# A change to a kernel

A Trainium2 kernel in raw Bass. Each change is traced through the code before it is run; then its result is given, and at the end why.

## The inputs

From the reference program:

~~~python
kernel_name = 'mk_vit_tower_cls_d1_tok_img768_r4_0d3323'
~~~

The reference program's inputs, by name, type and shape:

~~~text
x: float32 [16, 128, 128, 3]
cls_tok: float32 [1, 1, 192]
L0_tok_W: float32 [768, 192]
L0_tok_b: float32 [192]
L0_attn_w_qkv: float32 [192, 768]
L0_attn_temp: float32 [12, 1]
L0_attn_w_out: float32 [768, 192]
L0_attn_b_out: float32 [192]
L0_ffn_ln1_g: float32 [192]
L0_ffn_ln1_b: float32 [192]
L0_ffn_W1: float32 [768, 192]
L0_ffn_b1: float32 [768]
L0_ffn_ln2_g: float32 [768]
L0_ffn_ln2_b: float32 [768]
L0_ffn_W2: float32 [192, 768]
L0_ffn_b2: float32 [192]
L0_ffn_sparsity: float32 []
~~~

## The kernel

This version passes the check below. Parts that the changes do not touch are left out, as marked.

~~~python
from contextlib import ExitStack
import numpy as np
import concourse.bass as bass
from concourse import mybir
from concourse.alu_op_type import AluOpType as ALU
ACT = mybir.ActivationFunctionType
AX = mybir.AxisListType
F32 = mybir.dt.float32
BF16 = mybir.dt.bfloat16
I32 = mybir.dt.int32
F16 = mybir.dt.float16
U16 = mybir.dt.uint16
P = 128
BATCH = 16
PATCHES = 64
SEQ = PATCHES + 1
D = 192
HALF = D // 2
HID = 768
C = HID // P
HEADS = 12
IPT = P // PATCHES
TILES = BATCH // IPT
EPS = 1e-5
N_W = HID * D
WCOLS = N_W // P
HI_ROUNDS = 15
LO_ROUNDS = 16
ROUNDS = HI_ROUNDS + LO_ROUNDS
# ... lines 30 to 38 stand in the diff
LAST_ROUNDS = len(ATTN_PLAN) - 1
PROJECT_0 = 2
# ... lines 41 to 44 left out
def vit_block(nc, x_t, cls_tok, tok_w, rows3, w_qkv, temp_cols, w_out, ln1_gb, w1_flat, w1_t, b1,
              ln2_gb, w2_t, sparsity, head_cols, rows_ident, out):
    ctx = ExitStack()
    with ctx:
        def sb(name, shape, dt=F32):
            return ctx.enter_context(nc.sbuf_tensor(name, shape, dt))
        def pb(name, shape, dt=F32):
            return ctx.enter_context(nc.psum_tensor(name, shape, dt))
        def sem(name):
            return ctx.enter_context(nc.semaphore(name))
# ... lines 55 to 65 left out
        ri_sb = sb("ri_sb", [P, C + 1, P])
        hrows_sb = ri_sb[:, 0:C, :]
# ... lines 68 to 75 stand in the diff
        hn = sb("hn", [P, 2, D])
        hT_all = sb("hT_all", [HALF, 2, TILES * P + 1])
# ... lines 78 to 91 left out
        sp = sb("sp", [P, 2, 2])
# ... lines 93 to 111 left out
        w1t_sb = sb("w1t_sb", [HALF, 2, HID])
        w1neg = sb("w1neg", [HALF, 2, HID], BF16)
# ... lines 114 to 120 stand in the diff
        cg = sb("cg", [P, D])
# ... lines 122 to 127 left out
        gsum = sb("gsum", [P, 2, P + BATCH])
# ... lines 129 to 156 stand in the diff
        ps_l = pb("ps_l", [P, 512])
        ps_o = pb("ps_o", [P, 512])
        ps_t = pb("ps_t", [P, 512])
# ... lines 160 to 171 stand in the diff
        b1_in = sem("b1_in")
        ffn_in = sem("ffn_in")
        memsets = sem("memsets")
        ones_set = sem("ones_set")
# ... lines 176 to 227 left out
        ms_step = sem("ms_step")
        fin_step = sem("fin_step")
        stored = [sem("stored_even"), sem("stored_odd")]
        abs_done = sem("abs_done")
        halves_ready = sem("halves_ready")
        q_step = sem("q_step")
        cand_ready = sem("cand_ready")
        mask_ready = sem("mask_ready")
        part_done = sem("part_done")
# ... lines 237 to 243 stand in the diff
        next_ready = sem("next_ready")
        next_all = sem("next_all")
        tern_step = sem("tern_step")
        scale_ready = sem("scale_ready")
        gb_ready = sem("gb_ready")
        w2g_ready = sem("w2g_ready")
        bet_ready = sem("bet_ready")
# ... lines 251 to 257 stand in the diff
        NJ = len(JOBS)
        starts = [EARLY + TILES + sum(map(len, ATTN_PLAN[:i])) for i in range(len(ATTN_PLAN))]
        rounds_of = {i: {place: starts[i] + k for k, place in enumerate(places)}
                     for i, places in enumerate(ATTN_PLAN)}
        block = ctx.enter_context(nc.Block())
        def job(i):
            t, col, n = JOBS[i]
            return t, CLS_WITH if t == CLS else t, col, n, h1c[:] if t == CLS else h1[:, t, :]
# ... lines 266 to 269 left out
        def hid_half(i):
            return slice(i * HID // 2, (i + 1) * HID // 2)
        def stores_before(i, j):
            return sum(1 if t == CLS else IPT for t, _, _ in JOBS[i:j:2])
# ... lines 274 to 280 stand in the diff
            for t in range(2, TILES):
                sp.dma_start(x_sb[:, t], x_t[t]).then_inc(x_in[t], 16)
                if t == 3:
# ... lines 284 to 289 stand in the diff
            sp.wait_ge(b1_step, 5)
            for j in range(3):
                sp.dma_start(w1q[HALF + j:HALF + j + 1, 1, :], b1_parts[:, j, :]).then_inc(b1_in_w1q, 16)
            for i, (t, _, n) in enumerate(JOBS):
                sp.wait_ge(fin_step, 2 * (i + 1))
                if t == CLS:
                    sp.dma_start(out[:, 0, :], fin[0:n, i % 2, :]).then_inc(stored[i % 2], 16)
                else:
                    for b in range(IPT):
                        sp.dma_start(out[IPT * t + b, 1:SEQ, :],
                                     fin[PATCHES * b:PATCHES * (b + 1), i % 2, :]).then_inc(stored[i % 2], 16)
            for i in range(2):
                sp.wait_ge(stored[i], 16 * stores_before(i, NJ))
        def turn_bank(f):
            return ps_t if f % 2 == 0 else ps_b[:, 0, :]
        def embed_bank(t):
            return (ps_o, ps_b[:, 1, :], ps_l)[t % 3]
        def ffn_turn_bank(j):
            return ps_c if j % 2 == 0 else ps_l
        def hidden_bank(j):
            return ps_w if j % 2 == 0 else ps_b
        def contract_bank(j):
# ... lines 312 to 335 stand in the diff
                    if t == 0:
# ... lines 337 to 341 left out
                for k in ks:
                    last = nc.tensor.matmul(dst, x_sb[:, t, k, :], tokw_sb[:, k, :],
                                            start=(k == 0), stop=(k == C - 1))
                if ks[-1] == C - 1:
                    last.then_inc(tok_done, 1)
            def turn_hn(f):
# ... lines 348 to 351 left out
                for k in range(2):
                    last = nc.tensor.transpose(turn_bank(f)[0:HALF, k * P:k * P + n],
                                               hn[0:n, f % 2, k * HALF:(k + 1) * HALF], ident[0:n, 0:n])
                last.then_inc(hn_turned, 1)
            def project(t, cs):
# ... lines 357 to 364 left out
                for c in cs:
                    for k in range(2):
                        last = nc.tensor.matmul(ps_w[:, c // 3, (c % 3) * n:(c % 3 + 1) * n],
                                                wqkv_sb[:, k, c * P:(c + 1) * P], hT_all[:, k, at:at + n],
                                                start=(k == 0), stop=(k == 1))
                if cs[-1] == C - 1:
                    last.then_inc(w_done, 1)
            def logits(t):
# ... lines 373 to 377 left out
                for b in range(IPT):
                    for c in range(C):
                        j = 2 * (c % 3) + b
                        g = 32 * (c % 4)
                        last = nc.tensor.matmul(ps_l[g:g + 32, b * SEQ:(b + 1) * SEQ],
                                                invm[:, (c // 3) * 6 + j, :], wsq[:, t % 2, c // 3, j, :],
                                                start=(c < 4), stop=(c + 4 >= C), tile_position=(0, g))
                last.then_inc(logits_done, 1)
            def spread(t, cs):
# ... lines 387 to 393 left out
                for c in cs:
                    last = nc.tensor.matmul(ps_b[:, c // 3, (c % 3) * 2 * (SEQ + 1):(c % 3 + 1) * 2 * (SEQ + 1)],
                                            hrows_sb[:, c, :], pi[:, :, :].rearrange("h b n -> h (b n)"),
                                            start=True, stop=True)
                if cs[-1] == C - 1:
                    last.then_inc(spread_done, 1)
            def combine(t, cs):
# ... lines 401 to 406 left out
                for c in cs:
                    last = nc.tensor.matmul(ps_o[:, 0:D], oT[:, t % 2, c, :], wout_sb[:, c, :],
                                            start=(c == 0), stop=(c == C - 1))
                if cs[-1] == C - 1:
                    last.then_inc(out_done, 1)
            def combine_cls():
                pe.wait_ge(ocls_ready, TILES)
                pe.wait_ge(h1_ready, TILES)
                for c in range(C):
                    last = nc.tensor.matmul(ps_o[0:BATCH, 0:D], ocls[:, c, :], wout_sb[:, c, :],
                                            start=(c == 0), stop=(c == C - 1))
                last.then_inc(out_done, 1)
            def beta_row():
                pe.wait_ge(tern_step, 6)
                pe.wait_ge(bet_ready, 1)
                for c in range(C):
                    nc.tensor.matmul(ps_t[:, 0:D], bet_b[:, c, :], w2q[:, c, :], start=(c == 0), stop=(c == C - 1))
            def column_sums():
                pe.wait_ge(w2g_ready, C)
                for c in range(C):
                    last = nc.tensor.matmul(ps_t[:, D:2 * D], ones[:], w2g[:, c, 0:D],
# ... lines 428 to 438 stand in the diff
                    pe.wait_ge(gb_ready, 2)
# ... lines 440 to 446 left out
                for k in range(2):
                    at = 128 + k * width(t)
                    last = nc.tensor.transpose(bank[0:HALF, at:at + P], yn[:, t % 2, k * HALF:(k + 1) * HALF], ident)
                    if t == CLS_WITH:
                        last = nc.tensor.transpose(bank[0:HALF, at + P:at + P + BATCH],
                                                   ync[:, k * HALF:(k + 1) * HALF], ident[0:BATCH, 0:BATCH])
                last.then_inc(yn_turned, 1)
            def hidden(t):
# ... lines 455 to 467 left out
                for c in range(C):
                    if t == 0 and c == C // 2:
                        pe.wait_ge(tern_step, 4)
                    for k in range(2):
                        for j in range(3):
                            rows = HALF + 3 if k == 1 and j == 0 else HALF
                            last = nc.tensor.matmul(hidden_bank(t)[:, c // 3, (c % 3) * n:(c % 3 + 1) * n],
# ... lines 475 to 477 left out
                last.then_inc(hid_done, 1)
            def contract(i):
# ... lines 480 to 490 left out
                                     start=(c == 0), stop=(c == C - 1))
# ... lines 492 to 498 stand in the diff
                embed(1, range(3 * r, 3 * r + 3))
                total(r)
            pe.wait_ge(consts_in, 16)
            for t in range(TILES):
# ... lines 503 to 508 left out
                elif t == TILES - 1:
                    project(1, range(0, 4))
                count(EARLY + t)
                turn_hn(t)
                total(EARLY + t)
# ... lines 514 to 516 left out
            for s in range(TILES):
# ... lines 518 to 526 stand in the diff
                    project(s + 1, range(1, 2))
# ... lines 528 to 537 left out
                if s == LAST_ROUNDS + 1:
                    count(ROUNDS, both=True)
# ... lines 540 to 587 left out
        @block.scalar
# ... lines 589 to 609 stand in the diff
                if f == 0:
                    nc.scalar.copy(hT_all[:, :, P:P + 1], src[:, :, 0:1]).then_inc(hT_ready, 1)
                else:
                    at = (f - 1) * P + (f > 1)
                    nc.scalar.copy(hT_all[:, :, at:at + P], src).then_inc(hT_ready, 1)
            def w_parts(t):
                if t == 0:
                    for b in range(IPT):
                        src = ps_w[:, :, 0:3 * (P + 1)].rearrange("p k (c n) -> p k c n", n=P + 1)
                        yield (src[:, :, :, b * PATCHES:(b + 1) * PATCHES],
                               lambda buf, b=b: buf[:, 0].rearrange("p k (c b) n -> p k c b n", b=IPT)
                               [:, :, :, b, 0:PATCHES])
                else:
                    yield (ps_w[:, :, 0:3 * P].rearrange("p k (j n) -> p k j n", n=PATCHES),
                           lambda buf: buf[:, t % 2, :, :, 0:PATCHES])
            def square_w(t):
# ... lines 626 to 629 left out
                for src, at in w_parts(t):
                    last = nc.scalar.activation(at(wsq), src, ACT.Square)
                last.then_inc(wsq_ready, 1)
            def copy_w(t):
                if t >= 2:
                    act.wait_ge(wp_ready, t - 1)
                for src, at in w_parts(t):
                    last = nc.scalar.copy(at(w_s), src)
                last.then_inc(w_copied, 1)
            def exps(t):
                act.wait_ge(nmx_ready, t + 1)
                for b in range(IPT):
                    nc.scalar.activation(ex[:, b, :], ps_l[:, b * SEQ:(b + 1) * SEQ], ACT.Exp, bias=nmx[:, b:b + 1],
                                         accum_out=sm[:, b:b + 1]).then_inc(exp_done, 1)
            def scale_pi(t):
# ... lines 645 to 647 left out
                for b in range(IPT):
                    nc.scalar.activation(pi[:, b, 0:SEQ], ex[:, b, :], ACT.Copy, scale=rsm[:, b:b + 1],
                                         accum_out=sp[:, 0, b:b + 1]).then_inc(pi_scaled, 1)
            def spread_beta():
                act.wait_ge(gb_ready, 2)
                nc.scalar.copy(bet_b[:], gb2_s[:, 1, :].unsqueeze(2).to_broadcast([P, C, P])).then_inc(bet_ready, 1)
            def take_yT(t):
# ... lines 655 to 660 left out
                for k in range(2):
                    src = ffn_turn_bank(t)[0:HALF, 128 + k * n:128 + (k + 1) * n]
                    nc.scalar.activation(yT[:, t % 2, k, 0:n], src, ACT.Identity,
                                         scale=gb1_s[:, 0, k:k + 1], bias=gb1_s[:, 1, k:k + 1]).then_inc(yT_ready, 1)
                act.wait_ge(yT_ready, 2 * t + 2)
                nc.scalar.copy(y_parts[0:HALF, t % 2, 0, :, 0:n], yT[:, t % 2, :, 0:n]).then_inc(y_first, 1)
# ... lines 667 to 678 left out
            def gamma_w2():
                act.wait_ge(gb_ready, 2)
                act.wait_ge(tern_step, 6)
                for c in range(C):
# ... lines 683 to 707 stand in the diff
                                   [:, :, :, P]).then_inc(wcls_copied, 1)
# ... lines 709 to 749 left out
        def _(pool):
# ... lines 751 to 841 left out
            def add_crow(i):
# ... lines 843 to 848 left out
                nc.gpsimd.tensor_tensor(h, h, crow[0:n, :], ALU.add).then_inc(crow_in_h1, 1)
# ... lines 850 to 874 left out
        @block.vector
# ... lines 876 to 892 stand in the diff
            def q_op(ins):
                steps[0] += 1
                ins.then_inc(q_step, 1)
                dve.wait_ge(q_step, steps[0])
            def col(i):
                return qs[:, i:i + 1]
            q_op(nc.vector.tensor_scalar(col(0), q_sb[:], float(N_W - 1), None, ALU.mult))
            q_op(nc.vector.tensor_scalar(col(1), col(0), ROUND_MAGIC, None, ALU.add))
            q_op(nc.vector.tensor_scalar(col(1), col(1), ROUND_MAGIC, None, ALU.subtract))
# ... lines 902 to 968 stand in the diff
                if f >= 1:
# ... lines 970 to 975 left out
            def take_tok(t):
                dve.wait_ge(tok_done, t + 1)
                src = embed_bank(t)[:, 0:D]
                nc.vector.tensor_tensor(h0[:, t, :], src, tokb_sb, ALU.add).then_inc(h0_ready, 1)
            def norm_front(f):
# ... lines 981 to 986 left out
                nc.vector.tensor_scalar(hn[0:n, i, :], src, mv0[0:n, i, 0:1], rs0[0:n, i, 1:2],
                                        ALU.subtract, ALU.mult).then_inc(hn_ready, 1)
            def temp_cols_in():
                dve.wait_ge(attn_in, 16 * N_ATTN)
                nc.vector.tensor_tensor(tcols[:], hcols_sb[:], temp_rows_sb[:], ALU.mult).then_inc(tcols_ready, 1)
# ... lines 992 to 1003 left out
            def place_norms(t):
# ... lines 1005 to 1009 left out
                nc.vector.tensor_tensor(invm[:, :, :].rearrange("p (c b) h -> p c b h", b=IPT),
                                        tcols[:, :, :].unsqueeze(2).to_broadcast([P, C, IPT, 32]),
                                        inv[:, 1, :].rearrange("p (c b) -> p c b", b=IPT).unsqueeze(3)
                                        .to_broadcast([P, C, IPT, 32]), ALU.mult).then_inc(invm_ready, 1)
# ... lines 1014 to 1020 left out
            def sum_guard(t):
                dve.wait_ge(pi_scaled, 2 * (t + 1))
                nc.vector.tensor_scalar(sp[:, 1, :], sp[:, 0, :], 1e-8, None, ALU.add).then_inc(sp_ready, 1)
            def invert_sum(t):
                dve.wait_ge(sp_ready, t + 1)
                nc.vector.reciprocal(pi[:, :, SEQ], sp[:, 1, :]).then_inc(pi_ready, 1)
# ... lines 1027 to 1051 left out
            def take_out(t):
# ... lines 1053 to 1056 left out
                nc.vector.tensor_tensor(h1[:, t, :] if t < TILES else h1c[:], ps_o[0:n, 0:D], src, ALU.add)\
# ... lines 1058 to 1061 left out
                nc.vector.bn_stats(st1[0:n, t % 2, :], h1[:, t, :] if t < TILES else h1c[:]).then_inc(st1_step, 1)
            def aggr_mid(t):
# ... lines 1064 to 1120 stand in the diff
            def below(m, n=P):
                return sel[0:n, 11, m:m + 1]
# ... lines 1123 to 1129 stand in the diff
            def ternary_1(half):
                dve.wait_ge(tern_step, 2 * half + 1)
                cols = hid_half(half)
                nc.vector.scalar_tensor_tensor(w1q[0:HALF, :, cols], w1t_sb[:, :, cols], above(0, HALF),
                                               w1neg[:, :, cols], ALU.is_gt, ALU.subtract).then_inc(tern_step, 1)
            def ternary_2():
                nc.vector.tensor_scalar(w2neg, w2f_sb[:], below(1), None, ALU.is_lt).then_inc(tern_step, 1)
                dve.wait_ge(tern_step, 5)
                nc.vector.scalar_tensor_tensor(w2q, w2f_sb[:], above(1), w2neg,
                                               ALU.is_gt, ALU.subtract).then_inc(tern_step, 1)
            def scale_gb():
                dve.wait_ge(scale_ready, 1)
                dve.wait_ge(ffn_in, 16 * N_FFN)
                nc.vector.tensor_scalar(gb1_s[:], ln1gb_sb[:], w_scale[0:HALF, 0:1], None, ALU.mult)\
                    .then_inc(gb_ready, 1)
                nc.vector.tensor_scalar(gb2_s[:], ln2gb_sb[:], w_scale[:, 1:2], None, ALU.mult).then_inc(gb_ready, 1)
            def common_rows():
                dve.wait_ge(rows_done, 1)
                nc.vector.tensor_tensor(crow[:], ps_t[:, 0:D], b2_sb, ALU.add).then_inc(rows_ready, 1)
                nc.vector.tensor_scalar(cg[:], ps_t[:, D:2 * D], -1.0, None, ALU.mult).then_inc(rows_ready, 1)
# ... lines 1150 to 1156 left out
            def split_y(t):
# ... lines 1158 to 1162 left out
                nc.vector.tensor_tensor(second, yT[:, t % 2, :, 0:n], first, ALU.subtract).then_inc(y_step, 1)
                dve.wait_ge(y_step, 3 * t - 1)
                nc.vector.tensor_tensor(third, y_rest[:, :, 0:n], second, ALU.subtract).then_inc(y_step, 1)
            def sum_squares(t):
# ... lines 1167 to 1170 left out
                nc.vector.tensor_reduce(gsum[:, t % 2, 0:n], glsq[:, t % 2, :, 0:n].rearrange("p c n -> p n c"),
                                        AX.X, ALU.add).then_inc(gsum_ready, 1)
# ... lines 1173 to 1179 left out
            def add_product(i):
# ... lines 1181 to 1186 left out
                nc.vector.scalar_tensor_tensor(fin[0:n, b, :], contract_bank(i)[0:n, 0:D], ms[0:n, b, 2:3], h,
                                               ALU.mult, ALU.add).then_inc(fin_step, 1)
            def take_mean_off(i):
# ... lines 1190 to 1193 left out
                nc.vector.scalar_tensor_tensor(fin[0:n, b, :], cg[0:n, :], ms[0:n, b, 3:4], fin[0:n, b, :],
                                               ALU.mult, ALU.add).then_inc(fin_step, 1)
            masks(0)
            dve.wait_ge(row_in, 32)
# ... lines 1198 to 1211 stand in the diff
                next_cand(EARLY + t)
# ... lines 1213 to 1215 left out
                next_masks(EARLY + t)
# ... lines 1217 to 1219 left out
                if t == PROJECT_0 + 1:
                    temp_cols_in()
                if t == PROJECT_0 + 3:
                    norms(0)
            for s in range(LAST_ROUNDS + 1):
                rr = rounds_of[s]
                before = rounds_of.get(s - 1, {})
                if s >= 1 and 3 not in before:
                    weigh(s - 1)
                row_max(s)
                if 3 in before:
# ... lines 1231 to 1237 stand in the diff
                    sum_guard(s)
                    invert_sum(s)
                if 0 in rr:
                    next_masks(rr[0])
# ... lines 1242 to 1247 left out
                if s >= 3:
# ... lines 1249 to 1260 stand in the diff
                invert_norms(s + 1)
                if 2 in rr:
                    next_masks(rr[2])
                place_norms(s + 1)
# ... lines 1265 to 1271 stand in the diff
                    lower_statistic()
# ... lines 1273 to 1280 left out
            sum_guard(s)
# ... lines 1282 to 1288 stand in the diff
            guard_norms(s + 1)
# ... lines 1290 to 1305 stand in the diff
            take_chosen()
# ... lines 1307 to 1362 left out
def kernel(x, cls_tok, L0_tok_W, L0_tok_b, L0_attn_w_qkv, L0_attn_temp, L0_attn_w_out, L0_attn_b_out, L0_ffn_ln1_g,
# ... lines 1364 to 1366 left out
    def chunks(a, rows):
# ... lines 1368 to 1378 left out
    ins = {
# ... lines 1380 to 1406 left out
~~~

## The check

Each version is built for the chip and then run in the instruction-level simulator with its race detector on. The run must end, and the outputs must be finite and agree with the reference within bounds. A version can fail by a data race, a semaphore race, a deadlock, NaN or inf, wrong values, a read of memory that it has not written, or a refusal by the build. The simulator fills memory that was never written with NaN and refuses most reads of bytes that still belong to an earlier tile.

## Change 1, to the kernel above

~~~diff
--- before.py
+++ after.py
@@ -30,9 +30,11 @@
 BIG = 3.0e38
 LIFT = 2.0 ** 127
 ROUND_MAGIC = 1.5 * 2.0 ** 23
-MCH = WCOLS // P
-ONES_CH = 2
+KEYS = 2 * WCOLS
+MCH = KEYS // P
+ONES_CH = 11
 ONES_COLS = ONES_CH * P
+SIGN_COLS = KEYS - ONES_COLS
 EARLY = 2
 ATTN_PLAN = [(0, 1, 2, 3), (0, 2, 3), (0, 1, 2, 3), (0, 1, 2, 3), (0, 1, 2, 3), (0, 1)]
 assert EARLY + TILES + sum(map(len, ATTN_PLAN)) == ROUNDS and len(ATTN_PLAN) == TILES - 2
@@ -68,8 +70,10 @@
         ident = ri_sb[:, C, :]
         ones = sb("ones", [P, P])
         ones_bf = sb("ones_bf", [P, P], BF16)
-        twos_bf = sb("twos_bf", [P, 2], BF16)
-        half_n = sb("half_n", [P, 2], BF16)
+        twos_bf = sb("twos_bf", [P, 2, 2], BF16)
+        to_first = sb("to_first", [P, P], BF16)
+        to_second = sb("to_second", [P, P], BF16)
+        to_own = sb("to_own", [P, P], BF16)
         neg_half = sb("neg_half", [P, 1])
         h0 = sb("h0", [P, TILES, D])
         h0c = sb("h0c", [BATCH, D])
@@ -114,7 +118,7 @@
         gb1_s = sb("gb1_s", [HALF, 2, 2])
         gb2_s = sb("gb2_s", [P, 2, C])
         w2_work = sb("w2_work", [P, 2, WCOLS])
-        hi_value = w2_work[:, :, :]
+        hi_value = w2_work[:, :, :].rearrange("p i n -> p (i n)")
         w2q, w2neg = (w2_work[:, i, :].rearrange("p (c n) -> p c n", n=D) for i in range(2))
         w2g = sb("w2g", [P, C, D + 1])
         bet_b = sb("bet_b", [P, C, P])
@@ -129,28 +133,24 @@
         mom = sb("mom", [P, 2, 2])
         ms = sb("ms", [P, 2, 4])
         fin = sb("fin", [P, 2, D])
-        w1f_sb = sb("w1f_sb", [P, WCOLS])
         w2f_sb = sb("w2f_sb", [P, C, D])
-        w2f = w2f_sb[:, :, :].rearrange("p c n -> p (c n)")
-        flat = [w1f_sb[:, :], w2f]
-        absw = sb("absw", [P, 2, WCOLS])
-        hi16 = sb("hi16", [P, 2, WCOLS], U16)
-        lo16 = sb("lo16", [P, 2, WCOLS], U16)
-        wide = sb("wide", [P, 2, WCOLS])
-        cmask = sb("cmask", [P, 2, WCOLS], BF16)
-        asum = sb("asum", [P, 2])
-        part = sb("part", [P, 4], F16)
-        signs = sb("signs", [P, WCOLS - ONES_COLS], BF16)
-        cand_off = sb("cand_off", [P, 2])
-        cand = sb("cand", [P, 2])
-        base = sb("base", [P, 2, 2])
-        rise = sb("rise", [P, 2])
+        flat = sb("flat", [P, KEYS])
+        absw = sb("absw", [P, KEYS])
+        hi16 = sb("hi16", [P, KEYS], U16)
+        lo16 = sb("lo16", [P, KEYS], U16)
+        wide = sb("wide", [P, KEYS])
+        cmask = sb("cmask", [P, KEYS], BF16)
+        asum = sb("asum", [P, 1])
+        part = sb("part", [P, 3], F16)
+        signs = sb("signs", [P, SIGN_COLS], BF16)
+        cand = sb("cand", [P, 1])
+        base = sb("base", [P, 1])
         q_sb = sb("q_sb", [P, 1])
         qs = sb("qs", [P, 12])
-        hi_f = sb("hi_f", [P, 2])
-        hi_top = sb("hi_top", [P, 2])
-        bits = sb("bits", [P, 4, 2], I32)
+        hi_top = sb("hi_top", [P, 1])
+        bits = sb("bits", [P, 3], I32)
         sel = sb("sel", [P, 12, 2])
+        s_own = bits[:, 2:3].bitcast(F32)
         w_scale = sb("w_scale", [P, 2])
         ps_w = pb("ps_w", [P, 2, 512])
         ps_b = pb("ps_b", [P, 2, 512])
@@ -160,12 +160,13 @@
         ps_c = pb("ps_c", [P, 512])
         cnt_part = ps_c[:, 0:2]
         cnt_all = ps_c[:, 4:6]
+        cnt_own = ps_c[:, 4:5]
         asum_all = ps_c[:, 8:10]
         x_in = [sem(f"x_in{t}") for t in range(TILES)]
         tokw_in = sem("tokw_in")
         consts_in = sem("consts_in")
         row_in = sem("row_in")
-        flat_in = [sem("w1_flat_in"), sem("w2_flat_in")]
+        flat_in = sem("flat_in")
         q_in = sem("q_in")
         wqkv_in = sem("wqkv_in")
         attn_in = sem("attn_in")
@@ -237,7 +238,6 @@
         part_copied = sem("part_copied")
         count_done = sem("count_done")
         base_ready = sem("base_ready")
-        rise_ready = sem("rise_ready")
         hi_value_ready = sem("hi_value_ready")
         low_step = sem("low_step")
         select_step = sem("select_step")
@@ -251,7 +251,7 @@
         rows_done = sem("rows_done")
         rows_ready = sem("rows_ready")
         N_ATTN = 3
-        N_FFN = 3
+        N_FFN = 4
         CLS = TILES
         JOBS = [(t, 0, P) for t in range(TILES)]
         JOBS.insert(CLS_WITH + 1, (CLS, P, BATCH))
@@ -274,7 +274,7 @@
         @block.sync
         def _(sp):
             sp.dma_start(x_sb[:, 0], x_t[0]).then_inc(x_in[0], 16)
-            sp.dma_start(flat[0], w1_flat).then_inc(flat_in[0], 16)
+            sp.dma_start(flat[0:PATCHES, :], w1_flat.rearrange("(p r) n -> p (r n)", r=2)).then_inc(flat_in, 16)
             sp.dma_start(x_sb[:, 1], x_t[1]).then_inc(x_in[1], 16)
             sp.dma_start(h0c[:], cls_tok.partition_broadcast(BATCH)).then_inc(row_in, 16)
             sp.dma_start(rows3_sb[:], rows3.partition_broadcast(P)).then_inc(row_in, 16)
@@ -284,6 +284,7 @@
                     sp.dma_start(wqkv_sb[:], w_qkv).then_inc(wqkv_in, 16)
             sp.dma_start(wout_sb[:], w_out).then_inc(attn_in, 16)
             sp.dma_start(w1t_sb[:], w1_t).then_inc(ffn_in, 16)
+            sp.dma_start(w2f_sb[:], w2_t).then_inc(ffn_in, 16)
             sp.dma_start(b1_rest, b1).then_inc(b1_in, 16)
             sp.dma_start(ln1gb_sb[:], ln1_gb).then_inc(ffn_in, 16)
             sp.dma_start(ln2gb_sb[:], ln2_gb).then_inc(ffn_in, 16)
@@ -312,24 +313,25 @@
             return ps_t if j % 2 == 0 else ps_o
         def cands(r):
             return r + 1 if r < HI_ROUNDS else r + 2
+        def key_scale(r):
+            return 2.0 ** (r - HI_ROUNDS if r < HI_ROUNDS else r - ROUNDS)
         @block.tensor
         def _(pe):
             def count(r, both=False):
                 pe.wait_ge(mask_ready, r + 1)
-                for m in range(2):
-                    chunks = MCH if both or m == 0 else ONES_CH
-                    for k in range(chunks):
-                        last = nc.tensor.matmul(cnt_part[:, m:m + 1], cmask[:, m, k * P:(k + 1) * P],
-                                                twos_bf[:, both:both + 1], start=(k == 0), stop=(k == chunks - 1))
+                chunks = MCH if both else ONES_CH
+                for k in range(chunks):
+                    last = nc.tensor.matmul(cnt_part, cmask[:, k * P:(k + 1) * P], twos_bf[:, int(both), :],
+                                            start=(k == 0), stop=(k == chunks - 1))
                 last.then_inc(part_done, 1)
             def total(r, both=False):
                 pe.wait_ge(part_copied, r + 1)
                 if not both:
-                    nc.tensor.matmul(cnt_all, ones_bf[:], half_n[:], start=True, stop=False)
-                    nc.tensor.matmul(cnt_all, ones_bf[:], part[:, 0:2], start=False, stop=False)
-                    last = nc.tensor.matmul(cnt_all, ones_bf[:], part[:, 2:4], start=False, stop=True)
+                    nc.tensor.matmul(cnt_own, to_own[:], part[:, 2:3], start=True, stop=False)
+                    nc.tensor.matmul(cnt_own, to_first[:], part[:, 0:1], start=False, stop=False)
+                    last = nc.tensor.matmul(cnt_own, to_second[:], part[:, 1:2], start=False, stop=True)
                 else:
-                    last = nc.tensor.matmul(cnt_all, ones_bf[:], part[:, 0:4:3], start=True, stop=True)
+                    last = nc.tensor.matmul(cnt_all, ones_bf[:], part[:, 0:2], start=True, stop=True)
                 last.then_inc(count_done, 1)
             def embed(t, ks):
                 if ks[0] == 0:
@@ -428,11 +430,9 @@
                                             start=(c == 0), stop=(c == C - 1))
                 last.then_inc(rows_done, 1)
             def spread_next():
-                pe.wait_ge(next_ready, 2)
-                for m in range(2):
-                    last = nc.tensor.transpose(ps_t[:, m * P:(m + 1) * P],
-                                               sel[:, 0, m:m + 1].to_broadcast([P, P]), ident)
-                last.then_inc(next_all, 1)
+                pe.wait_ge(next_ready, 1)
+                nc.tensor.transpose(ps_t[:, P:2 * P], s_own.to_broadcast([P, P]), ident)
+                nc.tensor.transpose(ps_t[:, 0:P], sel[:, 0, 0:1].to_broadcast([P, P]), ident).then_inc(next_all, 1)
             def turn_yn(t):
                 pe.wait_ge(yn_ready, t + 1)
                 if t == 0:
@@ -492,7 +492,7 @@
                 pe.wait_ge(gsum_ready, ht + 1)
                 nc.tensor.matmul(dst[0:n, D + 1:D + 2], gsum[:, ht % 2, at:at + n], ones[:, 0:1],
                                  start=True, stop=True).then_inc(ffn_done, 1)
-            pe.wait_ge(ones_set, 4)
+            pe.wait_ge(ones_set, 3)
             embed(0, range(C))
             for r in range(EARLY):
                 count(r)
@@ -518,9 +518,11 @@
                 rr = rounds_of.get(s, {})
                 ahead = s + 1 < TILES
                 if s == 1:
-                    pe.wait_ge(abs_done, 2)
+                    pe.wait_ge(abs_done, 1)
                     pe.wait_ge(mask_ready, rr[0] + 1)
-                    nc.tensor.matmul(asum_all, ones[:], asum[:], start=True, stop=True)
+                    for m in range(2):
+                        own = slice(m * PATCHES, (m + 1) * PATCHES)
+                        nc.tensor.matmul(asum_all[:, m:m + 1], ones[own, :], asum[own, :], start=True, stop=True)
                 if 0 in rr:
                     count(rr[0])
                 if 2 <= s < TILES - 1:
@@ -589,21 +591,21 @@
         def _(act):
             act.dma_start(tokw_sb[:], tok_w).then_inc(tokw_in, 16)
             act.dma_start(q_sb[:], sparsity.partition_broadcast(P)).then_inc(q_in, 16)
-            act.dma_start(w2f_sb[:], w2_t).then_inc(flat_in[1], 16)
+            act.dma_start(flat[PATCHES:P, :], w2_t.rearrange("(p r) c n -> p (r c n)", r=2)).then_inc(flat_in, 16)
             act.dma_start(ri_sb[:], rows_ident).then_inc(consts_in, 16)
             act.dma_start(temp_rows_sb[:], temp_cols.partition_broadcast(P)).then_inc(attn_in, 16)
             act.dma_start(hcols_sb[:], head_cols).then_inc(attn_in, 16)
             def signs_of(r):
                 act.wait_ge(cand_ready, cands(r))
                 if r == 0:
-                    act.wait_ge(halves_ready, 2)
+                    act.wait_ge(halves_ready, 1)
                 keys = hi16 if r < HI_ROUNDS else lo16
-                with nc.allow_low_precision(reason="whole numbers up to WCOLS are exact in float16"):
-                    nc.scalar.activation(signs[:], keys[:, 1, ONES_COLS:], ACT.Sign, bias=cand[:, 1:2], scale=-1.0,
-                                         accum_out=part[:, 1:2])
+                with nc.allow_low_precision(reason="whole numbers up to SIGN_COLS are exact in float16"):
+                    nc.scalar.activation(signs[:], keys[:, ONES_COLS:], ACT.Sign, bias=cand[:], scale=-key_scale(r),
+                                         accum_out=part[:, 2:3])
             def copy_part(r):
                 act.wait_ge(part_done, r + 1)
-                nc.scalar.copy(part[:, 0:4:3], cnt_part).then_inc(part_copied, 1)
+                nc.scalar.copy(part[:, 0:2], cnt_part).then_inc(part_copied, 1)
             def copy_hT(f):
                 act.wait_ge(hn_turned, f + 1)
                 src = turn_bank(f)[0:HALF, 0:2 * P].rearrange("p (k n) -> p k n", k=2)
@@ -683,25 +685,24 @@
                     nc.scalar.activation(w2g[:, c, 0:D], w2q[:, c, :], ACT.Copy, scale=gb2_s[:, 0, c:c + 1])\
                         .then_inc(w2g_ready, 1)
             def lift_hi(m):
-                act.wait_ge(halves_ready, m + 1)
-                nc.scalar.activation(hi_value[:, m, :], hi16[:, m, :], ACT.Copy, scale=65536.0)\
+                act.wait_ge(halves_ready, 1)
+                cols = slice(m * WCOLS, (m + 1) * WCOLS)
+                nc.scalar.activation(hi_value[:, cols], hi16[:, cols], ACT.Copy, scale=65536.0)\
                     .then_inc(hi_value_ready, 1)
-            def magnitudes(m):
-                nc.scalar.activation(absw[:, m, :], flat[m], ACT.Abs, accum_out=asum[:, m:m + 1]).then_inc(abs_done, 1)
+            def magnitudes():
+                nc.scalar.activation(absw[:], flat[:], ACT.Abs, accum_out=asum[:]).then_inc(abs_done, 1)
             for r in range(EARLY):
                 lift_hi(r)
                 signs_of(r)
                 copy_part(r)
-            act.wait_ge(flat_in[0], 16)
-            magnitudes(0)
             for t in range(TILES):
                 r = EARLY + t
                 signs_of(r)
                 copy_part(r)
                 copy_hT(t)
-                if t == 0:
-                    act.wait_ge(flat_in[1], 16)
-                    magnitudes(1)
+                if t == 1:
+                    act.wait_ge(flat_in, 32)
+                    magnitudes()
                 if t == PROJECT_0 + 2:
                     act.wait_ge(w_done, 1)
                     nc.scalar.copy(wcls[:], ps_w[:, :, 0:3 * (P + 1)].rearrange("p k (c n) -> p k c n", n=P + 1)
@@ -876,17 +877,19 @@
         def _(dve):
             nc.vector.memset(ones[:], 1.0).then_inc(ones_set, 1)
             nc.vector.memset(ones_bf[:], 1.0).then_inc(ones_set, 1)
-            nc.vector.memset(twos_bf[:, 0:1], 2.0)
-            nc.vector.memset(twos_bf[:, 1:2], 2.0 / LIFT).then_inc(ones_set, 1)
-            nc.vector.memset(half_n[:, 0:1], 0.0)
-            nc.vector.memset(half_n[:, 1:2], float(WCOLS - ONES_COLS)).then_inc(ones_set, 1)
-            nc.vector.memset(part[:, 2:3], 0.0)
+            nc.vector.memset(twos_bf[:], 0.0)
+            for i, v in enumerate((2.0, 2.0 / LIFT)):
+                for m in range(2):
+                    nc.vector.memset(twos_bf[m * PATCHES:(m + 1) * PATCHES, i, m:m + 1], v)
+            for t in (to_first, to_second, to_own):
+                nc.vector.memset(t[:], 0.0)
+            nc.vector.memset(to_first[:, 0:PATCHES], 1.0)
+            nc.vector.memset(to_second[:, PATCHES:P], 1.0)
+            nc.vector.memset(to_own[0:PATCHES, 0:PATCHES], 1.0)
+            nc.vector.memset(to_own[PATCHES:P, PATCHES:P], 1.0).then_inc(ones_set, 1)
             nc.vector.memset(y_parts[HALF:HALF + 3, :, 0, 1, :], 1.0).then_inc(memsets, 1)
-            nc.vector.memset(cand_off[:, 0:1], 0.5)
-            nc.vector.memset(cand_off[:, 1:2], 0.0)
             def first_cands(rounds):
-                nc.vector.memset(cand[:, 0:1], 2.0 ** (rounds - 1))
-                nc.vector.memset(cand[:, 1:2], 2.0 ** (rounds - 1) - 0.5).then_inc(cand_ready, 1)
+                nc.vector.memset(cand[:], 0.5 - 0.5 ** (rounds + 1)).then_inc(cand_ready, 1)
             first_cands(HI_ROUNDS)
             dve.wait_ge(q_in, 16)
             steps = [0]
@@ -902,67 +905,48 @@
             q_op(nc.vector.tensor_tensor(col(2), col(1), col(0), ALU.is_gt))
             q_op(nc.vector.tensor_tensor(col(2), col(1), col(2), ALU.subtract))
             q_op(nc.vector.tensor_scalar(col(4), col(2), 0.0, float(N_W - 1), ALU.max, ALU.min))
-            q_op(nc.vector.tensor_scalar(col(8), col(4), 2.0, None, ALU.mult))
+            q_op(nc.vector.tensor_scalar(col(8), col(4), 2.0, float(SIGN_COLS * PATCHES), ALU.mult, ALU.subtract))
             q_op(nc.vector.tensor_tensor(col(3), col(0), col(2), ALU.subtract))
             q_op(nc.vector.tensor_scalar(col(6), col(3), -1.0, 1.0, ALU.mult, ALU.add))
             q_op(nc.vector.tensor_scalar(col(7), col(3), 0.0, None, ALU.is_gt))
             q_op(nc.vector.tensor_tensor(col(7), col(2), col(7), ALU.add))
             q_op(nc.vector.tensor_scalar(col(5), col(7), 0.0, float(N_W - 1), ALU.max, ALU.min))
-            for m in range(2):
-                dve.wait_ge(flat_in[m], 16)
-                v = flat[m].bitcast(U16).rearrange("p (n e) -> p n e", e=2)
-                nc.vector.tensor_scalar(hi16[:, m, :], v[:, :, 1], 0x7FFF, None, ALU.bitwise_and)\
-                    .then_inc(halves_ready, 1)
-            def step(r):
-                return 2.0 ** ((HI_ROUNDS if r < HI_ROUNDS else ROUNDS) - 1 - r)
+            words = flat[:, :].bitcast(U16).rearrange("p (n e) -> p n e", e=2)
+            dve.wait_ge(flat_in, 32)
+            nc.vector.tensor_scalar(hi16[:], words[:, :, 1], 0x7FFF, None, ALU.bitwise_and).then_inc(halves_ready, 1)
             def masks(r):
                 dve.wait_ge(cand_ready, cands(r))
                 keys = hi16 if r < HI_ROUNDS else lo16
                 if r == 0:
-                    dve.wait_ge(halves_ready, 2)
-                nc.vector.tensor_scalar(cmask[:, 0, :], keys[:, 0, :], cand[:, 0:1], None, ALU.is_lt)
-                nc.vector.tensor_scalar(cmask[:, 1, 0:ONES_COLS], keys[:, 1, 0:ONES_COLS], cand[:, 1:2], None,
-                                        ALU.is_lt).then_inc(mask_ready, 1)
-                set_base(r)
-            def set_base(r):
-                nc.vector.tensor_scalar(base[:, r % 2, :], cand[:], step(r) / 2, None, ALU.subtract)\
-                    .then_inc(base_ready, 1)
-            def test(r):
+                    dve.wait_ge(halves_ready, 1)
+                nc.vector.tensor_scalar(cmask[:, 0:ONES_COLS], keys[:, 0:ONES_COLS], key_scale(r), cand[:],
+                                        ALU.mult, ALU.is_lt).then_inc(mask_ready, 1)
+                nc.vector.tensor_scalar(base[:], cand[:], 2.0, 0.5, ALU.mult, ALU.subtract).then_inc(base_ready, 1)
+            def next_cand(r):
                 dve.wait_ge(count_done, r + 1)
-                nc.vector.tensor_scalar(rise[:], cnt_all, col(8), step(r), ALU.is_le, ALU.mult)\
-                    .then_inc(rise_ready, 1)
-            def next_cand(r):
-                dve.wait_ge(rise_ready, r + 1)
                 dve.wait_ge(base_ready, r + 1)
-                nc.vector.tensor_tensor(cand[:], base[:, r % 2, :], rise[:], ALU.add).then_inc(cand_ready, 1)
+                nc.vector.scalar_tensor_tensor(cand[:], cnt_own, col(8), base[:], ALU.is_le, ALU.add)\
+                    .then_inc(cand_ready, 1)
             def next_masks(r):
                 if r == HI_ROUNDS - 1:
                     dve.wait_ge(cand_ready, cands(r) + 1)
                     low_keys()
+                if r + 1 < ROUNDS:
                     masks(r + 1)
-                elif r + 1 < ROUNDS:
-                    keys = hi16 if r + 1 < HI_ROUNDS else lo16
-                    nc.vector.tensor_scalar(cmask[:, 0, :], keys[:, 0, :], rise[:, 0:1], base[:, r % 2, 0:1],
-                                            ALU.subtract, ALU.is_lt)
-                    nc.vector.tensor_scalar(cmask[:, 1, 0:ONES_COLS], keys[:, 1, 0:ONES_COLS], rise[:, 1:2],
-                                            base[:, r % 2, 1:2], ALU.subtract, ALU.is_lt).then_inc(mask_ready, 1)
-                    dve.wait_ge(cand_ready, cands(r + 1))
-                    set_base(r + 1)
             def low_keys():
-                nc.vector.tensor_tensor(hi_f[:], cand[:], cand_off[:], ALU.subtract).then_inc(low_step, 1)
+                nc.vector.tensor_scalar(hi_top[:], cand[:], 65536.0, None, ALU.mult).then_inc(low_step, 1)
                 dve.wait_ge(low_step, 1)
-                nc.vector.tensor_scalar(hi_top[:], hi_f[:], 65536.0, None, ALU.mult).then_inc(low_step, 1)
-                dve.wait_ge(low_step, 2)
                 dve.wait_ge(hi_value_ready, 2)
                 for m in range(2):
-                    v = flat[m].bitcast(U16).rearrange("p (n e) -> p n e", e=2)
-                    nc.vector.scalar_tensor_tensor(wide[:, m, :], hi_value[:, m, :], hi_top[:, m:m + 1], v[:, :, 0],
+                    cols = slice(m * WCOLS, (m + 1) * WCOLS)
+                    nc.vector.scalar_tensor_tensor(wide[:, cols], hi_value[:, cols], hi_top[:], words[:, cols, 0],
                                                    ALU.subtract, ALU.add).then_inc(low_step, 1)
                 for m in range(2):
-                    dve.wait_ge(low_step, 3 + m)
-                    nc.vector.tensor_scalar(lo16[:, m, :], wide[:, m, :], 0.0, 65535.0, ALU.max, ALU.min)\
+                    cols = slice(m * WCOLS, (m + 1) * WCOLS)
+                    dve.wait_ge(low_step, 2 + m)
+                    nc.vector.tensor_scalar(lo16[:, cols], wide[:, cols], 0.0, 65535.0, ALU.max, ALU.min)\
                         .then_inc(low_step, 1)
-                dve.wait_ge(low_step, 6)
+                dve.wait_ge(low_step, 5)
                 first_cands(LO_ROUNDS)
             def stats_front(f):
                 n = BATCH if f == 0 else P
@@ -1064,57 +1048,52 @@
                 n = P if t < TILES else BATCH
                 dve.wait_ge(st1_step, 2 * t + 1)
                 nc.vector.bn_aggr(mv1[0:n, t, :], st1[0:n, t % 2, :]).then_inc(st1_step, 1)
-            done = [0]
-            s_lo = bits[:, 3, :].bitcast(F32)
-            def sel_op(ins):
-                done[0] += 1
-                ins.then_inc(select_step, 1)
-                dve.wait_ge(select_step, done[0])
             def lower_statistic():
+                nc.vector.tensor_copy(bits[:, 0:1], hi_top[:]).then_inc(select_step, 1)
                 dve.wait_ge(cand_ready, ROUNDS + 2)
-                sel_op(nc.vector.tensor_tensor(bits[:, 0, :], cand[:], cand_off[:], ALU.subtract))
-                sel_op(nc.vector.tensor_copy(bits[:, 1, :], hi_f[:]))
-                sel_op(nc.vector.tensor_scalar(bits[:, 2, :], bits[:, 1, :], 16, None, ALU.logical_shift_left))
-                sel_op(nc.vector.tensor_tensor(bits[:, 3, :], bits[:, 2, :], bits[:, 0, :], ALU.bitwise_or))
+                nc.vector.tensor_copy(bits[:, 1:2], cand[:]).then_inc(select_step, 1)
+                dve.wait_ge(select_step, 2)
+                nc.vector.tensor_tensor(bits[:, 2:3], bits[:, 0:1], bits[:, 1:2], ALU.bitwise_or)\
+                    .then_inc(select_step, 1)
             def low_masks():
-                dve.wait_ge(abs_done, 2)
+                dve.wait_ge(abs_done, 1)
                 dve.wait_ge(part_done, ROUNDS)
-                for m in range(2):
-                    last = nc.vector.tensor_scalar(cmask[:, m, :], absw[:, m, :], s_lo[:, m:m + 1], LIFT,
-                                                   ALU.is_le, ALU.mult)
-                last.then_inc(mask_ready, 1)
-            def smallest_above(m):
+                dve.wait_ge(select_step, 3)
+                nc.vector.tensor_scalar(cmask[:], absw[:], s_own, LIFT, ALU.is_le, ALU.mult).then_inc(mask_ready, 1)
+            def smallest_above():
                 dve.wait_ge(mask_ready, ROUNDS + 1)
-                nc.vector.tensor_tensor_reduce(out=wide[:, m, :], in0=cmask[:, m, :], in1=absw[:, m, :],
+                nc.vector.tensor_tensor_reduce(out=wide[:], in0=cmask[:], in1=absw[:],
                                                scale=1.0, scalar=BIG, op0=ALU.add, op1=ALU.min,
-                                               accum_out=sel[:, 0, m:m + 1]).then_inc(next_ready, 1)
+                                               accum_out=sel[:, 0, 0:1]).then_inc(next_ready, 1)
+            s_lo = ps_t[:, P:2 * P:PATCHES]
             def compare_counts():
                 dve.wait_ge(count_done, ROUNDS + 1)
                 nc.vector.tensor_scalar(sel[:, 3, :], cnt_all, 0.5, col(5), ALU.mult, ALU.is_gt)\
                     .then_inc(select_step, 1)
             def choose_low():
-                dve.wait_ge(select_step, 5)
+                dve.wait_ge(next_all, 1)
+                dve.wait_ge(select_step, 4)
                 nc.vector.tensor_tensor(sel[:, 4, :], sel[:, 3, :], s_lo, ALU.mult).then_inc(select_step, 1)
                 nc.vector.tensor_scalar(sel[:, 5, :], sel[:, 3, :], -1.0, 1.0, ALU.mult, ALU.add).then_inc(select_step, 1)
                 nc.vector.tensor_scalar(sel[:, 8, :], s_lo, col(6), None, ALU.mult).then_inc(select_step, 1)
             def least_next():
                 dve.wait_ge(next_all, 1)
-                nc.vector.tensor_reduce(sel[:, 2, :], ps_t[:, 0:2 * P].rearrange("p (m k) -> p m k", m=2),
+                nc.vector.tensor_reduce(sel[:, 2, :], ps_t[:, 0:P].rearrange("p (m k) -> p m k", m=2),
                                         AX.X, ALU.min).then_inc(select_step, 1)
             def choose_next():
-                dve.wait_ge(select_step, 9)
+                dve.wait_ge(select_step, 8)
                 nc.vector.tensor_tensor(sel[:, 6, :], sel[:, 5, :], sel[:, 2, :], ALU.mult).then_inc(select_step, 1)
             def take_chosen():
-                dve.wait_ge(select_step, 10)
+                dve.wait_ge(select_step, 9)
                 nc.vector.tensor_tensor(sel[:, 7, :], sel[:, 4, :], sel[:, 6, :], ALU.add).then_inc(select_step, 1)
             def weigh_chosen():
-                dve.wait_ge(select_step, 11)
+                dve.wait_ge(select_step, 10)
                 nc.vector.tensor_scalar(sel[:, 9, :], sel[:, 7, :], col(3), None, ALU.mult).then_inc(select_step, 1)
             def threshold():
-                dve.wait_ge(select_step, 12)
+                dve.wait_ge(select_step, 11)
                 nc.vector.tensor_tensor(sel[:, 10, :], sel[:, 8, :], sel[:, 9, :], ALU.add).then_inc(select_step, 1)
             def negative_threshold():
-                dve.wait_ge(select_step, 13)
+                dve.wait_ge(select_step, 12)
                 nc.vector.tensor_scalar(sel[:, 11, :], sel[:, 10, :], -1.0, None, ALU.mult).then_inc(select_step, 1)
             def above(m, n=P):
                 return sel[0:n, 10, m:m + 1]
@@ -1123,7 +1102,7 @@
             def negatives_1(half):
                 if half == 0:
                     dve.wait_ge(ffn_in, 16 * N_FFN)
-                    dve.wait_ge(select_step, 14)
+                    dve.wait_ge(select_step, 13)
                 cols = hid_half(half)
                 nc.vector.tensor_scalar(w1neg[:, :, cols], w1t_sb[:, :, cols], below(0, HALF), None, ALU.is_lt)\
                     .then_inc(tern_step, 1)
@@ -1198,14 +1177,12 @@
             stats_front(0)
             aggr_front(0)
             for r in range(EARLY):
-                test(r)
                 next_cand(r)
                 next_masks(r)
                 if r == 0:
                     norm_front(0)
             for t in range(TILES):
                 take_tok(t)
-                test(EARLY + t)
                 stats_front(t + 1)
                 if t == PROJECT_0 + 4:
                     guard_norms(0)
@@ -1231,7 +1208,6 @@
                     weigh(s - 1)
                 soft_scale(s)
                 if 0 in rr:
-                    test(rr[0])
                     next_cand(rr[0])
                 if s == 1:
                     nc.vector.tensor_scalar(w_scale[:], asum_all, 1.0 / N_W, None, ALU.mult).then_inc(scale_ready, 1)
@@ -1249,12 +1225,9 @@
                     stats_mid(s - 3)
                     aggr_mid(s - 3)
                 if 1 in rr:
-                    test(rr[1])
                     next_cand(rr[1])
                     next_masks(rr[1])
                 norms(s + 1)
-                if 2 in rr:
-                    test(rr[2])
                 guard_norms(s + 1)
                 if 2 in rr:
                     next_cand(rr[2])
@@ -1265,7 +1238,6 @@
                 if s >= 1:
                     sum_dots(s - 1)
                 if 3 in rr:
-                    test(rr[3])
                     next_cand(rr[3])
                     next_masks(rr[3])
                 if s == LAST_ROUNDS:
@@ -1282,7 +1254,7 @@
             stats_mid(s - 3)
             invert_sum(s)
             aggr_mid(s - 3)
-            smallest_above(0)
+            smallest_above()
             sum_dots(s - 1)
             norms(s + 1)
             invert_att(s - 1)
@@ -1290,16 +1262,15 @@
             scale_gb()
             invert_norms(s + 1)
             place_norms(s + 1)
-            smallest_above(1)
             take_out(s - 2)
             stats_mid(s - 2)
             compare_counts()
             row_max(s + 1)
             aggr_mid(s - 2)
-            choose_low()
             weigh(s)
             norm_mid(0)
             soft_scale(s + 1)
+            choose_low()
             least_next()
             choose_next()
             take_out(s - 1)
~~~

### Trace

1. Hunks in order.
 - Constants: KEYS=2304, MCH=18, ONES_CH=11, ONES_COLS=1408, SIGN_COLS=896.
 - Tiles: `twos_bf` [P,2,2]; new `to_first`, `to_second`, `to_own`; `hi_value` flattened. `flat` [P,KEYS] holds w1 on partitions 0-63 and w2 on 64-127, and `w2f_sb` gets its own load. `cand`, `base`, `asum`, `hi_top` become [P,1], `part` [P,3], `bits` [P,3].
 - PSUM: `cnt_own` = `ps_c[:,4:5]`. Semaphores: one `flat_in`, no `rise_ready`, N_FFN=4.
 - SP: the w1 half of `flat`, and the new `w2f_sb` load.
 - PE: `count`, `total`, `spread_next`, `ones_set` 3, two K=64 matmuls for `asum_all`.
 - ACT: w2 half of `flat`, scaled signs, `part` columns, `lift_hi`, one `magnitudes` at t == 1.
 - DVE: memsets, scaled candidates, masks, low keys, selection with renumbered `select_step`, moved `choose_low`, `test` calls removed.

2. Do the loads cover `flat`? `w1_flat` is 128x1152, so `(p r) n -> p (r n)` gives 64x2304. `w2_t` 128x6x192 gives the same. Both increment `flat_in`, and both readers wait for 32, the full sum, so no partial count can release them. `ffn_in` receives w1t, w2f, ln1gb, ln2gb = 64 = 16*N_FFN. `negatives_1(0)` waits for it before the w2 ternary reads `w2f_sb`.

3. Is the scaled search the same binary search? Round 0: scale 2^-15, cand 0.5-2^-16, so key < 16383.5. Then `base` = 2*cand-0.5 = 0.5-2^-15 against scale 2^-14: key < 8191.5; with the +1, key < 24575.5. Round 14 (scale 1/2): cand = (2k+0.5)/2, base = 2k, and the result is 2k or 2k+1, an integer. That makes removal of `cand_off` right. Low rounds start at 0.5-2^-17 with scale 2^-16: key < 32767.5. Every value fits fp32. No compared threshold equals a key, so Sign never gives 0.

4. Counts. `cnt_part[j,m]` is twice the count in half m, at most 2*11*64=1408, exact in float16. Sign sums are at most 896. The own sign sum is 2*below - 896*64 over a half, and `col(8)` = 2*col(4) - 57344 matches. `to_first` fills output rows 0-63 from `part[:,0]`, `to_second` rows 64-127 from `part[:,1]`, and `to_own` keeps sign sums inside each half. In the `both` count, 2^127 * 2^-126 = 2; at most 2304 and even, exact in float16. `ones_bf` then gives both totals on every row.

5. Are candidate buffers protected without double buffering? `masks(r)` reads `cand`, writes `base` and increments `base_ready` to r+1. `next_cand(r)` waits for `count_done` r+1 and `base_ready` r+1 before writing `cand`. `masks(r+1)` waits for that write before touching `base`. ACT's read of `cand` precedes `copy_part(r)` in its strict FIFO, which leads to `part_copied`, `total`, `count_done`. The next `signs_of` waits for the new `cand`, hence for the previous `total`, before writing `part[:,2:3]`. Closed.

6. `cand_ready` by hand: first memset 1; rounds 0, 1 give 2, 3; round 14 gives 16; `first_cands(LO_ROUNDS)` 17 = cands(15); round 30 gives 33 = ROUNDS+2. `low_step`: hi_top 1, wide 2 and 3, lo16 4 and 5. The waits 1, 2, 3, 5 fit, and `first_cands` follows 5, so `lo16` and the old `cand` are settled.

7. Initialisation: `ones`, `ones_bf` and the final `to_own` memset make 3. Zero memsets of `twos_bf` and the `to_*` tiles are followed with no wait by partial memsets of the same bytes. Is that a race? All are writes on VectorE, whose queue is strict FIFO as the Trainium skill's PSUM page says. The VectorE page's DRAIN warning concerns a read after a write, and no memset reads. The last carries the increment PE awaits. The order of overlapping writes thus rests on the in-order pipe; a small doubt stays over how strictly the detector treats it.

8. `asum_all`: m=0 uses partitions 0-63, m=1 uses 64-127, both writing one column of `ps_c` over all quadrants, back to back. The Trainium skill's PSUM page warns that different row tiles writing one bank and quadrant at once collide, with silently wrong sums at 1-2 columns. PE order alone is not stated to be enough there. Does anything separate them? No wait stands between. This is a real chip hazard; whether the simulator models row-tile overlap is not shown. Arithmetically each gives its own half's sum, and the second `start=True` clears bits but keeps data. DVE reads after `count_done` of rr[0], later on PE. `abs_done` 1 comes from ACT at t == 1, before s == 1, so the wait can be met.

9. Selection counts: bits copies 1 and 2, OR 3, compare 4, choose_low 5-7, least_next 8, choose_next 9, take 10, weigh 11, threshold 12, negative 13. The waits 2, 3, 4, 8, 9, 10, 11, 12, 13 all fit. `hi_top` is at most 32767*65536 < 2^31, so int32 conversion is exact; OR adds the low word.

10. `spread_next` writes `ps_t[i,P+j]=s_own[j]`. The strided `s_lo` picks j=0 and 64, the two weights' statistics. The first P columns reduce in groups of 64. `next_all` rides on the second transpose and covers both. `choose_low` waits for it before reading PSUM and takes one PSUM tensor per op. It now sits directly before `least_next`, which waits on the same semaphore, so no new blocking. `beta_row` overwrites `ps_t` only after `tern_step` 6, behind these reads.

11. Last consumers: `low_masks` waits for `select_step` 3 and `part_done` ROUNDS, then writes all 2304 columns before the 18-chunk count. `smallest_above` uses exactly those bytes. `lift_hi` needs `halves_ready` 1, which is given once. SBUF grows by about 5 KiB; the full total cannot be formed. Left-out lines are not judged.

12. Arithmetic, counts and waits agree. The riskiest new accesses are the two row-tile matmuls of step 8 and the overlapping memsets of step 7. The memsets are closed by VectorE order and `ones_set`; the matmul pair has no separating wait and leaves the main doubt, as a conflict report. The likeliest forecast is that the version passes.

Verdict before the run: it passes the check (chance of passing: 69 in 100).

### Result

The version failed with a data race.

~~~text
RaceCondition: Single-core race (core 0)
WRITE(twos_bf) without proper synchronization with prior op WRITE(twos_bf) which is DVE instruction #3, but this WRITE is only synchronized with DVE instructions through #0.
Prior Instruction I-2230 : DVE Memset out=[dt.uint32@twos_bf_set:[[2, 128], [1, 2]]] mode=Const constant=0 
Current Instruction I-2231 : DVE Memset out=[dt.bfloat16@twos_bf_set:[[4, 64], [1, 1]]] mode=Const constant=16384 
~~~

## Trying a fix

The message sets two DVE writes against each other. The prior one, I-2230, is DVE instruction #3, after the memsets of `ones` and `ones_bf`: it zeroes all of `twos_bf`. The current one, I-2231, puts 2.0 into one column of 64 partitions of the same tile. DVE has waited for none of its own instructions, hence "through #0". Step 7 took queue order for enough, but the detector asks for a wait or an explicit drain between overlapping writes on VectorE. The change's fill-then-patch memsets set it off; `to_first`, `to_second` and `to_own` repeat the slip. A repair needs either waits or explicit drains, or writes that share no byte. Disjoint writes suit best: every element is written once, no semaphore count moves, and the last memset still gives `ones_set` its third increment.

~~~diff
--- before.py
+++ after.py
@@ -878,14 +878,13 @@
             nc.vector.memset(ones[:], 1.0).then_inc(ones_set, 1)
             nc.vector.memset(ones_bf[:], 1.0).then_inc(ones_set, 1)
-            nc.vector.memset(twos_bf[:], 0.0)
-            for i, v in enumerate((2.0, 2.0 / LIFT)):
-                for m in range(2):
-                    nc.vector.memset(twos_bf[m * PATCHES:(m + 1) * PATCHES, i, m:m + 1], v)
-            for t in (to_first, to_second, to_own):
-                nc.vector.memset(t[:], 0.0)
-            nc.vector.memset(to_first[:, 0:PATCHES], 1.0)
-            nc.vector.memset(to_second[:, PATCHES:P], 1.0)
-            nc.vector.memset(to_own[0:PATCHES, 0:PATCHES], 1.0)
-            nc.vector.memset(to_own[PATCHES:P, PATCHES:P], 1.0).then_inc(ones_set, 1)
+            for m in range(2):
+                own = slice(m * PATCHES, (m + 1) * PATCHES)
+                for c in range(2):
+                    cols = slice(c * PATCHES, (c + 1) * PATCHES)
+                    for i, v in enumerate((2.0, 2.0 / LIFT)):
+                        nc.vector.memset(twos_bf[own, i, c:c + 1], v if c == m else 0.0)
+                    nc.vector.memset((to_first, to_second)[m][:, cols], 1.0 if c == m else 0.0)
+                    last = nc.vector.memset(to_own[own, cols], 1.0 if c == m else 0.0)
+            last.then_inc(ones_set, 1)
             nc.vector.memset(y_parts[HALF:HALF + 3, :, 0, 1, :], 1.0).then_inc(memsets, 1)
             def first_cands(rounds):
~~~

The eight column memsets of `twos_bf`, the two halves each of `to_first` and `to_second` and the four blocks of `to_own` cover every byte once, so no pair of these writes overlaps. The values are unchanged and `ones_set` still reaches 3 after the last of them. What remains is a later fault that this early stop hid, above all the two row-tile matmuls into `asum_all`; the printed waits elsewhere appear closed. Chance of passing: 77 in 100.

The patched version failed with a data race.

~~~text
PsumBankConflict: PSUM bank conflict (core 0): PE WRITE(ps_c) and the earlier PE WRITE(ps_c) both use PSUM bank 7, partitions 0-31, and nothing orders them: the earlier instruction is PE instruction #319 and engine PE is only synchronized with PE instructions through #304. PSUM collision: two Tensor Engine matmuls from different row tiles (stationary operands at SBUF partitions 0 and 64, tiling mode 64x128) write the same PSUM bank quadrant (partitions 0-127 and 0-127) without ordering. The PE array runs different row tiles of one tiling mode concurrently; on trn2 this is NRT error 1004 (PSUM_COLLISION) at 4 or more fp32 columns per matmul and silently wrong sums at 1-2 columns. Order the two with a semaphore wait, or put them on different banks. (neuron-cc's scheduler fences such pairs, in a pass concourse does not run; Tile serializes the accesses to each PSUM bank.)
[cut]
~~~

### A second try, on top of the first

The first try closed its fault: the memset race is gone, and a second fault that it hid now shows, the pair step 8 doubted. PE instruction #319 is the earlier write; at the later one PE has seen its own work only through #304. The two `asum_all` matmuls take `ones` and `asum` from partitions 0 and 64, so they are different row tiles, and both write all partitions of `ps_c`, bank 7. Columns 8 and 9 differ, but the hazard goes by bank and quadrant. The change set it off by splitting one 128-row matmul into two 64-row ones. The message is cut after its advice. Its semaphore wait is the smaller remedy: another bank would move part of `asum_all`. Each matmul now increments `asum_step`, and PE waits before going on.

~~~diff
--- before.py
+++ after.py
@@ -240,4 +240,5 @@
         base_ready = sem("base_ready")
         hi_value_ready = sem("hi_value_ready")
+        asum_step = sem("asum_step")
         low_step = sem("low_step")
         select_step = sem("select_step")
@@ -523,5 +524,7 @@
                     for m in range(2):
                         own = slice(m * PATCHES, (m + 1) * PATCHES)
-                        nc.tensor.matmul(asum_all[:, m:m + 1], ones[own, :], asum[own, :], start=True, stop=True)
+                        nc.tensor.matmul(asum_all[:, m:m + 1], ones[own, :], asum[own, :],
+                                         start=True, stop=True).then_inc(asum_step, 1)
+                        pe.wait_ge(asum_step, m + 1)
                 if 0 in rr:
                     count(rr[0])
~~~

PE now waits for `asum_step` 1 before the second matmul and for 2 before the next count, so the row tiles never overlap and each wait depends only on a matmul already issued. The second increment follows the first wait, so the count cannot race. One semaphore is added where the change removed two. The remaining risk is a further fault in the selection or in left-out lines that this stop hid. Chance of passing: 82 in 100.

The patched version passed the check.

The check confirms that the two faults shown are gone and that no third one stops the simulated run; the patched version was not run on a chip. The patch cures both: no initialising writes overlap, and the row tiles are ordered. It gives up the overlap of the two `asum_all` matmuls. The wait for 2 is more order than the message asks. A different bank for one of them was the other remedy offered.

## Why change 1 failed

The rule behind the message decides the first fault: two overlapping writes need a wait or an explicit drain between them when both are on VectorE. Before the change, `twos_bf[:, 0:1]` and `twos_bf[:, 1:2]` were disjoint. For a chip, the Trainium skill's VectorE page denies that DRAIN makes a same-engine read after write safe and says that an instruction that is not held starts earlier; harm to these writes remains unclear.

The second rule is the one that step 8 cited: different row tiles of one tiling mode that write one bank and quadrant need ordering by software, whichever columns they use. The single 128-row `asum_all` matmul had no second row tile.

The trace in hindsight. Step 7 visited the right lines and closed them wrongly: "All are writes on VectorE, whose queue is strict FIFO". It took issue order for completion, and took a DRAIN warning about reads as leave for overlapping writes. The printed code pointed the other way: `q_op` follows each dependent DVE step with `dve.wait_ge(q_step, steps[0])`, and the old constant memsets never overlapped. The increment on the last `to_own` memset only informs PE; it puts nothing between two DVE writes.

Step 12 repeated the false closure ("The memsets are closed by VectorE order and `ones_set`") and ranked the `asum_all` pair as the main doubt. The second run bore out that doubt from step 8: the checker does model row tiles. Having found no wait there, the trace should have forecast a failure. Instead step 12 called a pass the likeliest forecast.

To carry over. When two writes on VectorE touch the same bytes, as a whole-tile fill followed by partial fills does, look for a wait or an explicit drain between them; this checker does not accept VectorE queue order in its place. When matmuls from different row tiles of one tiling mode write one PSUM bank and quadrant, as after a split by rows, look likewise for a wait or an explicit drain between them.
